# Moving the layer-norm inverse square root and shift from the Vector engine to GpSimd

A Trainium2 kernel in raw Bass, reviewed for correctness before it was run.

## The reference

~~~python
import numpy as np
import jax
import jax.numpy as jnp
def _softmax(x, axis=-1):
    return jax.nn.softmax(x, axis=axis)
def _gelu(x):
    return jax.nn.gelu(x, approximate=True)
def _silu(x):
    return jax.nn.silu(x)
def _sigmoid(x):
    return jax.nn.sigmoid(x)
def _layernorm(x, axis=-1, eps=1e-05):
    m = jnp.mean(x, axis=axis, keepdims=True)
    v = jnp.var(x, axis=axis, keepdims=True)
    return (x - m) / jnp.sqrt(v + eps)
def _scatter_add(tgt, idx, src, axis=0):
    return tgt.at[idx].add(src)
def _segment_sum(src, seg, n):
    return jax.ops.segment_sum(src, seg, n)
kernel_name = 'mk_adaln_d1_jaxref_r4_08cac4'
def setup_inputs(seed: int=0):
    np.random.seed(seed)
    _w = jnp.asarray
    def _L0_attn_setup():
        import jax, jax.numpy as jnp
        import numpy as np
        ROPE_DIM = 64
        GN_GROUPS = 32
        GN_CHANNELS = 512
        GN_EPS = 1e-05
        def rope_rotate(x):
            T = x.shape[-2]
            inv_freq = 1.0 / 10000.0 ** (jnp.arange(0, ROPE_DIM, 2, dtype=jnp.float32) / ROPE_DIM)
            freqs = jnp.arange(T, dtype=jnp.float32)[:, None] * inv_freq[None, :]
            freqs = jnp.repeat(freqs, 2, axis=-1)
            cos, sin = (jnp.cos(freqs), jnp.sin(freqs))
            xr = x[..., :ROPE_DIM]
            x1, x2 = (xr[..., 0::2], xr[..., 1::2])
            rot = jnp.stack((-x2, x1), axis=-1).reshape(xr.shape)
            xr = xr * cos + rot * sin
            return jnp.concatenate([xr, x[..., ROPE_DIM:]], axis=-1)
        def group_norm_rows(x2d, weight, bias):
            N, Cc = x2d.shape
            xg = x2d.reshape(N, GN_GROUPS, Cc // GN_GROUPS)
            mu = xg.mean(-1, keepdims=True)
            var = xg.var(-1, keepdims=True)
            xn = ((xg - mu) * jax.lax.rsqrt(var + GN_EPS)).reshape(N, Cc)
            return xn * weight + bias
        def _reference_tuple_inner(X, S_n, W_Q, hh_b, gn_weight, gn_bias):
            B, T, _ = X.shape
            Q = jax.nn.relu(rope_rotate(X @ W_Q))
            H = jnp.tanh(Q + hh_b)
            C = H.shape[-1]
            out = group_norm_rows(H.reshape(-1, C), gn_weight, gn_bias).reshape(B, T, C)
            out = jnp.swapaxes(out, -2, -1).reshape(B, T, C)
            return (out, S_n)
        key = jax.random.key(seed)
        ks = jax.random.split(key, 4)
        B, T, I, C = (2, 1024, 512, 512)
        X = jax.random.normal(ks[0], (B, T, I), dtype=jnp.float32)
        S_n = jnp.zeros((B, C), dtype=jnp.float32)
        W_Q = jax.random.normal(ks[1], (I, C), dtype=jnp.float32) / I
        hh_b = jax.random.normal(ks[2], (C,), dtype=jnp.float32) * 0.02
        gn_weight = jnp.ones((C,), dtype=jnp.float32)
        gn_bias = jnp.zeros((C,), dtype=jnp.float32)
        return {'X': X, 'S_n': S_n, 'W_Q': W_Q, 'hh_b': hh_b, 'gn_weight': gn_weight, 'gn_bias': gn_bias}
    _L0_attn_in = _L0_attn_setup()
    def _L0_ffn_setup():
        import jax, jax.numpy as jnp
        import numpy as np
        HIDDEN = 512
        INTER = 1376
        LUT_SIZE = 16
        def _ghost_linear(x, idx, lut):
            w = lut[idx]
            return jnp.einsum('bsh,oh->bso', x, w)
        key = jax.random.key(seed)
        k_x, k_lut, k_g, k_u, k_d = jax.random.split(key, 5)
        x = jax.random.normal(k_x, (2, 1024, HIDDEN), dtype=jnp.float32)
        lut = jax.random.normal(k_lut, (LUT_SIZE,), dtype=jnp.float32) * 0.02
        gate_idx = jax.random.randint(k_g, (INTER, HIDDEN), 0, LUT_SIZE, dtype=jnp.int32)
        up_idx = jax.random.randint(k_u, (INTER, HIDDEN), 0, LUT_SIZE, dtype=jnp.int32)
        down_idx = jax.random.randint(k_d, (HIDDEN, INTER), 0, LUT_SIZE, dtype=jnp.int32)
        return {'x': x, 'lut': lut, 'gate_idx': gate_idx, 'up_idx': up_idx, 'down_idx': down_idx}
    _L0_ffn_in = _L0_ffn_setup()
    _L0_c = _w((lambda *s: np.random.randn(*s).astype(np.float32) * 0.05)(2, 512))
    _L0_wmod = _w((lambda *s: np.random.randn(*s).astype(np.float32) * 0.05)(512, 6 * 512) * 512 ** (-0.5))
    _d = {'L0_attn_X': _L0_attn_in['X'], 'L0_attn_S_n': _L0_attn_in['S_n'], 'L0_attn_W_Q': _L0_attn_in['W_Q'], 'L0_attn_hh_b': _L0_attn_in['hh_b'], 'L0_attn_gn_weight': _L0_attn_in['gn_weight'], 'L0_attn_gn_bias': _L0_attn_in['gn_bias'], 'L0_ffn_lut': _L0_ffn_in['lut'], 'L0_ffn_gate_idx': _L0_ffn_in['gate_idx'], 'L0_ffn_up_idx': _L0_ffn_in['up_idx'], 'L0_ffn_down_idx': _L0_ffn_in['down_idx'], 'L0_c': _L0_c, 'L0_wmod': _L0_wmod}
    _x0 = _d['L0_attn_X']
    _d['L0_attn_X'] = jax.random.normal(jax.random.fold_in(jax.random.key(seed), 1), (2, 2048, 512), dtype=_x0.dtype)
    del _x0
    return _d
def reference(L0_attn_X, L0_attn_S_n, L0_attn_W_Q, L0_attn_hh_b, L0_attn_gn_weight, L0_attn_gn_bias, L0_ffn_lut, L0_ffn_gate_idx, L0_ffn_up_idx, L0_ffn_down_idx, L0_c, L0_wmod):
    def _L0_attn_ref(X, S_n, W_Q, hh_b, gn_weight, gn_bias):
        import jax, jax.numpy as jnp
        import numpy as np
        ROPE_DIM = 64
        GN_GROUPS = 32
        GN_CHANNELS = 512
        GN_EPS = 1e-05
        def rope_rotate(x):
            T = x.shape[-2]
            inv_freq = 1.0 / 10000.0 ** (jnp.arange(0, ROPE_DIM, 2, dtype=jnp.float32) / ROPE_DIM)
            freqs = jnp.arange(T, dtype=jnp.float32)[:, None] * inv_freq[None, :]
            freqs = jnp.repeat(freqs, 2, axis=-1)
            cos, sin = (jnp.cos(freqs), jnp.sin(freqs))
            xr = x[..., :ROPE_DIM]
            x1, x2 = (xr[..., 0::2], xr[..., 1::2])
            rot = jnp.stack((-x2, x1), axis=-1).reshape(xr.shape)
            xr = xr * cos + rot * sin
            return jnp.concatenate([xr, x[..., ROPE_DIM:]], axis=-1)
        def group_norm_rows(x2d, weight, bias):
            N, Cc = x2d.shape
            xg = x2d.reshape(N, GN_GROUPS, Cc // GN_GROUPS)
            mu = xg.mean(-1, keepdims=True)
            var = xg.var(-1, keepdims=True)
            xn = ((xg - mu) * jax.lax.rsqrt(var + GN_EPS)).reshape(N, Cc)
            return xn * weight + bias
        def _reference_tuple_inner(X, S_n, W_Q, hh_b, gn_weight, gn_bias):
            B, T, _ = X.shape
            Q = jax.nn.relu(rope_rotate(X @ W_Q))
            H = jnp.tanh(Q + hh_b)
            C = H.shape[-1]
            out = group_norm_rows(H.reshape(-1, C), gn_weight, gn_bias).reshape(B, T, C)
            out = jnp.swapaxes(out, -2, -1).reshape(B, T, C)
            return (out, S_n)
        return _reference_tuple_inner(X, S_n, W_Q, hh_b, gn_weight, gn_bias)[0]
    def _L0_ffn_ref(x, lut, gate_idx, up_idx, down_idx):
        import jax, jax.numpy as jnp
        import numpy as np
        HIDDEN = 512
        INTER = 1376
        LUT_SIZE = 16
        def _ghost_linear(x, idx, lut):
            w = lut[idx]
            return jnp.einsum('bsh,oh->bso', x, w)
        gate = _ghost_linear(x, gate_idx, lut)
        up = _ghost_linear(x, up_idx, lut)
        h = jax.nn.silu(gate) * up
        return _ghost_linear(h, down_idx, lut)
    x = L0_attn_X
    mod = (_silu(L0_c) @ L0_wmod).reshape(L0_c.shape[0], 6, 1, -1)
    sa, ca, ga, sb, cb, gb = (mod[:, 0], mod[:, 1], mod[:, 2], mod[:, 3], mod[:, 4], mod[:, 5])
    ga = (2 * (ga >= 0) - 1) * jnp.maximum(jnp.abs(ga), 0.25)
    gb = (2 * (gb >= 0) - 1) * jnp.maximum(jnp.abs(gb), 0.25)
    h = _layernorm(x, axis=-1) * (1 + ca) + sa
    x = x + ga * _L0_attn_ref(h, L0_attn_S_n, L0_attn_W_Q, L0_attn_hh_b, L0_attn_gn_weight, L0_attn_gn_bias)
    h = _layernorm(x, axis=-1) * (1 + cb) + sb
    x = x + gb * _L0_ffn_ref(h, L0_ffn_lut, L0_ffn_gate_idx, L0_ffn_up_idx, L0_ffn_down_idx)
    return x
_drawn_inputs = setup_inputs
def setup_inputs(seed=0):
    import zlib
    import numpy as np
    out = dict(_drawn_inputs(seed))
    spreads = {'L0_attn_S_n': (0.0, 0.1),
     'L0_attn_gn_weight': (1.0, 0.2),
     'L0_attn_gn_bias': (0.0, 0.341)}
    factors = {}
    for name, (base, spread) in spreads.items():
        noise = np.random.default_rng([zlib.crc32(name.encode()), seed]).standard_normal(out[name].shape)
        drawn = base * np.exp(spread * noise) if base else spread * noise
        out[name] = jnp.asarray(drawn.astype(out[name].dtype))
    for name, factor in factors.items():
        out[name] = (out[name] * factor).astype(out[name].dtype)
    return out
~~~

## The kernel before

This version passed the check below.

Parts that the change does not touch are left out, as marked.

~~~python
from contextlib import ExitStack, contextmanager
import numpy as np
import concourse.bass as bass
from concourse import mybir
F32 = mybir.dt.float32
F16 = mybir.dt.float16
I32 = mybir.dt.int32
ALU = mybir.AluOpType
ACT = mybir.ActivationFunctionType
AX = mybir.AxisListType.X
RMAX = bass.bass_isa.ReduceOp.max
P = 128
BATCH, T, C = 2, 2048, 512
BLK = 512
A = BLK // P
K = C // P
NB = T // BLK
F = 1376
J = -(-F // P)
F_LAST = F - (J - 1) * P
GRP, GSZ = 32, 16
ROPE = 64
S = 2
G = BATCH * NB // S
LUT = 16
EPS = 1e-5
RSQRT_SEED = float(0x5F3759DF)
EXP1 = float(1 << 23)
SA, CA, GA, SB, CB, GB = range(6)
NCH = 3 * J
AHEAD = 4
SUMMED = AHEAD * NB + 6
POOL_PAIRS = 2
V, HALF = LUT // 2, P // 2
SPLIT = ((0, 0), (0, 1), (1, 0))
class Steps:
    def __init__(self, eng, sem):
        self.eng, self.sem, self.base, self.n = eng, sem, 0, 0
    def mark(self, ins):
        ins.then_inc(self.sem, 1)
        self.n += 1
    def wait(self):
        self.eng.wait_ge(self.sem, self.base + self.n)
    def step(self, ins):
        self.mark(ins)
        self.wait()
    @contextmanager
    def loop(self, first, end, per):
        start = self.base + self.n
        with self.eng.Fori(first, end) as i:
            self.base, self.n = start + (i - first) * per, 0
            yield i
            assert self.n == per, self.n
        self.base, self.n = start + (end - first) * per, 0
def reach(eng, sem, value):
    if not isinstance(value, int) or value > 0:
        eng.wait_ge(sem, value)
def build(nc, x, wq, hh_b, gn_w, gn_b, lut, idx, c_t, wmod, cos, sin, out):
    x2_dram = nc.dram_tensor("x2_dram", (BATCH, NB, P, A * C), F32, kind="Internal").ap()
    bias_dram = nc.dram_tensor("bias_dram", (BATCH, P, K * C), F32, kind="Internal").ap()
# ... lines 61 to 63 left out
    with ExitStack() as ctx:
        def sb(name, shape, dt):
            return ctx.enter_context(nc.sbuf_tensor(name, shape, dt))
        def sem(name):
            return ctx.enter_context(nc.semaphore(name))
        w_all = sb("w_all", [P, 2 * NCH * BLK], F16)
        W = [w_all[:, h * NCH * BLK:(h + 1) * NCH * BLK] for h in range(2)]
        MOD_AT = (0, 8, NCH, 16, NCH + 16, NCH + 24)
        DIAG_AT = 24
# ... lines 73 to 78 left out
        H = work[:, 0:A * C].rearrange("p (a n) -> p a n", a=A)
        hq_all = work[:, A * C:2 * A * C].bitcast(F16)
        hq = [hq_all[:, h * K * BLK:(h + 1) * K * BLK].rearrange("p (k n) -> p k n", k=K) for h in range(2)]
        R = [sb(f"R{i}", [P, A * C], F32) for i in range(2)]
# ... lines 83 to 85 left out
        WQ = [sb(f"WQ{h}", [P, K, C], F16) for h in range(2)]
# ... lines 87 to 104 left out
        st = sb("st", [P, A, 6], F32)
        mv = sb("mv", [P, A, 2], F32)
        ls = sb("ls", [P, 5, A], F32)
        gs = sb("gs", [P, 4, A * GRP], F32)
        col = sb("col", [P, 16], F32)
        hd = sb("hd", [P, S, BLK], F32)
        ps = ctx.enter_context(nc.psum_tensor("ps", [P, 8 * BLK], F32))
        def bank(i):
            return ps[:, i * BLK:(i + 1) * BLK]
        GU, TB, QY = (0, 1, 2, 3), (4, 5), (6, 7)
        def part(t, i):
            return t[:, i * BLK:(i + 1) * BLK]
        onehot = [hid[i][:, 0:LUT * BLK].rearrange("p (v h n) -> p v h n", v=V, h=2) for i in range(2)]
        idx_sum = [hid[i][:, LUT * BLK:(LUT + 4) * BLK].bitcast(I32).rearrange("p (h n) -> p h n", h=2)
                   for i in range(2)]
        idx16 = [hid[i][:, (LUT + 4) * BLK:(LUT + 6) * BLK].rearrange("p (h n) -> p h n", h=2) for i in range(2)]
        bias_rows = [h2[b].rearrange("p s k n -> p (s k n)").bitcast(F32) for b in range(BATCH)]
        idx_sel = [h32[:, i].bitcast(I32) for i in range(2)]
        bit = [sq[:, i].bitcast(I32) for i in range(2)]
        mask = [xa[:, i].bitcast(I32) for i in range(3)]
        pairs = [[part(work, g) for g in range(8)], [part(R[g // 4], g % 4) for g in range(8)]]
        (c_wqmax, c_wqall, c_sq, c_isq, c_s, c_is, c_sh, c_kappa, c_kappa2, c_e, c_tmp) = \
            (col[:, i:i + 1] for i in range(11))
        def idx_loaded(w, par):
            if isinstance(w, int) and w < SUMMED:
                return 16 * (w - par) + 32
            return 8 * (w - par) + 16 + 8 * SUMMED
        x_in = sem("x_in"); x_in_h = sem("x_in_h"); rows_in = [sem("rows_in0"), sem("rows_in1")]
        wq_in = sem("wq_in"); const_in = sem("const_in"); rope_in = sem("rope_in")
        mod_in = [sem(f"mod_in{s}") for s in range(6)]
        idx_in = [sem("idx_in0"), sem("idx_in1")]
        x2_out = sem("x2_out"); x2_rest = sem("x2_rest"); y_out = [sem("y_out0"), sem("y_out1")]
        id_zero = sem("id_zero"); id_ready = sem("id_ready"); wq_all = sem("wq_all")
        dstep = sem("dstep")
        silu_c = sem("silu_c"); vec_mm = sem("vec_mm"); row_mm = sem("row_mm")
        vec_ready = sem("vec_ready"); row_ready = sem("row_ready")
        wq_max = sem("wq_max"); wq_ready = sem("wq_ready")
        ln_stats = sem("ln_stats"); xn_ready = sem("xn_ready"); xt_ready = sem("xt_ready")
        h32_ready = sem("h32_ready"); hi_ready = sem("hi_ready"); lo_ready = sem("lo_ready")
        q_ready = sem("q_ready"); q_taken = sem("q_taken"); pre_tanh = sem("pre_tanh"); tanh_ready = sem("tanh_ready")
        centered = sem("centered"); squared = sem("squared"); sq_summed = sem("sq_summed")
        g_ready = sem("g_ready"); gt_ready = sem("gt_ready"); x2_ready = sem("x2_ready")
        lut_split = sem("lut_split"); esel_ready = sem("esel_ready"); diag_ready = sem("diag_ready")
        idx_used = sem("idx_used"); idx16_ready = sem("idx16_ready")
        onehot_ready = sem("onehot_ready"); w_sum = sem("w_sum")
        bias_rows_ready = sem("bias_rows_ready"); bias_out = sem("bias_out"); rows_added = [sem("rows_added0"), sem("rows_added1")]
        bit_ready = sem("bit_ready"); w_hi = sem("w_hi"); pool_pairs = sem("pool_pairs")
        pairs_ready = sem("pairs_ready"); w_built = sem("w_built")
        gu_ready = sem("gu_ready"); silu_ready = sem("silu_ready"); hd_ready = sem("hd_ready")
        hid_hi_ready = sem("hid_hi_ready"); hid_ready = sem("hid_ready")
        y_ready = sem("y_ready"); o_ready = sem("o_ready")
        block = ctx.enter_context(nc.Block())
        SELECT_AFTER = [u * 7 // 4 for u in range(NCH - SUMMED)]
        LN_A = [0, 1, 2, 3, 8, 9, 10, 11]
        LN_B = [4, 5, 6, 7, 12, 13, 14, 15]
        R_A = [0, 1, 2, 3, 6, 7, 8, 9]
        R_D = [4, 5, 10, 11, 12, 13, 14, 15]
        @block.sync
        def _(sp):
            def load_x(src, m, tile=xa):
                reach(sp, xt_ready, K * m if tile is xa else 0)
                sp.dma_start(tile[:], src).then_inc(x_in if tile is xa else x_in_h, 16)
            def load_idx(w, par):
                if isinstance(w, int) and w < SUMMED:
                    reach(sp, idx16_ready, w - 1)
                    for d in range(2):
                        sp.dma_start(idx_sum[par][d * HALF:(d + 1) * HALF],
                                     idx[w].rearrange("(h p) n -> p h n", h=2)).then_inc(idx_in[par], 16)
                else:
                    reach(sp, idx_used, w - 1 - SUMMED)
                    sp.dma_start(idx_sel[par], idx[w] if isinstance(w, int) else
                                 idx[bass.ds(w, 1)].squeeze(0)).then_inc(idx_in[par], 16)
            def load_rows(r, src):
                sp.dma_start(R[r].rearrange("p (q n) -> p q n", q=A), src).then_inc(rows_in[r], 16)
            def rows_of_block(b, q):
                return x.rearrange("b (m p q) n -> b q p m n", p=P, q=A)[b, q]
            def x2_of_block(b, q):
                return x2_dram.rearrange("b m p (q n) -> b q p m n", q=A)[b, q]
            sp.dma_start(cT[:], c_t).then_inc(const_in, 16)
            sp.dma_start(lutS[:], lut.partition_broadcast(P)).then_inc(const_in, 16)
            sp.dma_start(hhS[:], hh_b.partition_broadcast(P)).then_inc(const_in, 16)
            sp.dma_start(gnw[:], gn_w).then_inc(const_in, 16)
            sp.dma_start(gnb[:], gn_b).then_inc(const_in, 16)
# ... lines 188 to 208 left out
            for q in range(NB):
                if q == 0:
                    store_bias(0)
                if q + 1 < NB:
                    load_x(x_toks[0, q + 1], q + 1)
                    reach(sp, x2_out, 16 * q)
                    load_rows((q + 1) % 2, rows_of_block(0, q + 1))
                last = q == NB - 1
# ... lines 217 to 228 left out
            sp.wait_ge(x2_out, 16 * NB)
            load_x(x2_rows[0, 0], LN_B[0])
            load_idx(AHEAD * (NB + 1) - 1, 1)
            sp.wait_ge(x2_rest, 16 * (K - 1))
            load_x(x2_rows[0, 1], LN_B[1], H)
            for w in range(AHEAD * (NB + 1), SUMMED):
                load_idx(w, w % 2)
            sp.wait_ge(lo_ready, K * (LN_B[1] + 1))
            for w in (SUMMED, SUMMED + 1):
                load_idx(w, w % 2)
# ... lines 239 to 242 left out
            def load_ffn_block(blk):
                load_x(x2_rows[blk // NB, blk % NB], LN_B[blk])
            def out_rows_of(g, s, first):
                blk = g * S + s
# ... lines 247 to 250 left out
            def down_io(g):
                for s in range(S):
# ... lines 253 to 255 left out
                    if g == 0 and s == 1:
                        load_x(x_toks[1, 0], LN_A[NB])
                    if g == 1 and s == 1:
                        load_ffn_block(3 * S)
# ... lines 260 to 265 left out
            for g in range(G):
# ... lines 267 to 269 left out
                if g == 1:
                    for q in range(NB):
# ... lines 272 to 275 left out
                        if q + 1 < NB:
                            load_x(x_toks[1, q + 1], LN_A[n] + 1)
                            if q == 0:
                                sp.wait_ge(y_out[R_A[n + 1] % 2], 16 * A)
                            reach(sp, x2_out, 16 * n)
                            load_rows(R_A[n + 1] % 2, rows_of_block(1, q + 1))
                        sp.wait_ge(x2_ready, K * (n + 1))
                        sp.dma_start(x2_of_block(1, q), R[R_A[n] % 2].rearrange("p (q n) -> p q n", q=A)) \
                          .then_inc(x2_out, 16)
                    sp.wait_ge(x2_out, 16 * BATCH * NB)
                    load_ffn_block(2 * S)
                for s in range(S):
                    load_down_rows(g, s)
                down_io(g)
            for r in range(2):
                sp.wait_ge(y_out[r], 16 * A * BATCH * NB // 2)
        @block.gpsimd
        def _(pool):
            nc.gpsimd.memset(ident[:], 0.0).then_inc(id_zero, 1)
            pool.wait_ge(id_zero, 1)
            nc.gpsimd.affine_select(out=ident[:], in_=ident[:], compare_op=ALU.not_equal, fill=1.0, base=0,
                                    pattern=[[-1, P]], channel_multiplier=1).then_inc(id_ready, 1)
            pool.wait_ge(id_ready, 1)
            nc.gpsimd.tensor_tensor(esel[:], ident[:, 0:HALF], ident[:, HALF:P], ALU.add).then_inc(esel_ready, 1)
            pool.wait_ge(esel_ready, 1)
            pool.wait_ge(lut_split, 1)
            for h in range(2):
                for v_ in range(V):
                    ins = nc.gpsimd.tensor_scalar(diag[:, v_, h * HALF:(h + 1) * HALF], esel[:],
                                                  lutQ[:, h, v_:v_ + 1], None, ALU.mult)
            ins.then_inc(diag_ready, 1)
            pool.wait_ge(wq_max, 1)
            nc.gpsimd.partition_all_reduce(c_wqall, c_wqmax, P, RMAX).then_inc(wq_all, 1)
            def split_lo(m, hi, lo):
                for k in range(K):
                    pool.wait_ge(hi_ready, K * m + k + 1)
                    nc.gpsimd.tensor_tensor(lo[:, k], h32[:, k % 2], hi[:, k], ALU.subtract).then_inc(lo_ready, 1)
            def some_pairs(w, par):
                pool.wait_ge(bit_ready, w - SUMMED + 1)
                pool.wait_ge(w_built, w - 1)
                for g in range(POOL_PAIRS):
                    ins = nc.gpsimd.tensor_scalar(pairs[par][g], bit[par], lutD[:, g:g + 1],
                                                  lutS[:, 2 * g:2 * g + 1], ALU.mult, ALU.add)
                ins.then_inc(pool_pairs, 1)
            def table_lo(w, par):
                pool.wait_ge(w_hi, w - SUMMED + 1)
                hi, lo = (W[h][:, bass.ds(w * BLK, BLK)] for h in range(2))
                nc.gpsimd.tensor_tensor(lo, pairs[par][0], hi, ALU.subtract).then_inc(w_built, 1)
            def add_bias_rows(n, b):
                r = R_A[n] % 2
                pool.wait_ge(rows_in[r], 16 * (R_A[n] // 2 + 1))
                pool.wait_ge(bias_out, 16 * (b + 1))
                nc.gpsimd.dma_start(R[r][:], bias_dram[b], accum_op=ALU.add).then_inc(rows_added[r], 16)
            split_lo(0, hq[0], hq[1])
            for q in range(NB - 1):
                add_bias_rows(q, 0)
                split_lo(q + 1, hq[0], hq[1])
            add_bias_rows(NB - 1, 0)
            split_lo(LN_B[0], h2[0][:, 0], h2[1][:, 0])
            split_lo(LN_B[1], h2[0][:, 1], h2[1][:, 1])
            some_pairs(SUMMED, SUMMED % 2)
            w = SUMMED
            for u in range(S * J):
                at = u * BLK
                pool.wait_ge(hid_hi_ready, u + 1)
                nc.gpsimd.tensor_tensor(hid[1][:, at:at + BLK], hd[:, u % S], hid[0][:, at:at + BLK],
                                        ALU.subtract).then_inc(hid_ready, 1)
                if u in SELECT_AFTER and w + 1 < NCH:
                    some_pairs(w + 1, (w + 1) % 2)
                if u in SELECT_AFTER:
                    table_lo(w, w % 2)
                    w += 1
            for g in range(G):
                if g == 1:
                    split_lo(LN_A[NB], hq[0], hq[1])
                    for n in range(NB, 2 * NB):
                        add_bias_rows(n, 1)
                        if n + 1 < 2 * NB:
                            split_lo(LN_A[n + 1], hq[0], hq[1])
                if g + 1 < G:
                    for s in range(S):
                        split_lo(LN_B[(g + 1) * S + s], h2[0][:, s], h2[1][:, s])
        @block.scalar
        def _(act):
            def norm(m, x_=xa):
                act.wait_ge(ln_stats, m + 1)
                for a in range(A):
                    ins = nc.scalar.activation(x_[:, a], x_[:, a], ACT.Identity,
                                               bias=ls[:, 3, a:a + 1], scale=ls[:, 2, a:a + 1])
                ins.then_inc(xn_ready, 1)
            def affine(m, scale, shift, b, dest, dest_free, banks=TB, halves=(0, 1)):
                for k2 in (2 * h for h in halves):
                    for k in (k2, k2 + 1):
                        act.wait_ge(xt_ready, K * m + k + 1)
                        reach(act, lo_ready, K * m + max(k - 1, 0))
                        nc.scalar.activation(h32[:, k % 2], bank(banks[k % len(banks)]), ACT.Identity,
                                             bias=vec[:, shift, k, b:b + 1], scale=vec[:, scale, k, b:b + 1]) \
                          .then_inc(h32_ready, 1)
                    for k in (k2, k2 + 1):
                        act.wait_ge(h32_ready, K * m + k + 1)
                        if k == 0:
                            dest_free()
                        nc.scalar.activation(dest[:, k], h32[:, k % 2], ACT.Copy).then_inc(hi_ready, 1)
            def tanh(n, a):
                act.wait_ge(pre_tanh, A * n + a + 1)
                nc.scalar.activation(H[:, a], H[:, a], ACT.Tanh, scale=c_isq).then_inc(tanh_ready, 1)
            def square(n, a):
                act.wait_ge(centered, A * n + a + 1)
                reach(act, sq_summed, A * n + max(a - 1, 0))
                nc.scalar.activation(sq[:, a % 2], H[:, a], ACT.Square).then_inc(squared, 1)
            def silu(g, j, s):
                u = (g * J + j) * S + s
                act.wait_ge(gu_ready, u + 1)
                reach(act, hd_ready, u - 1)
                nc.scalar.activation(sg[:, s], bank(GU[2 * s]), ACT.Silu, scale=c_is).then_inc(silu_ready, 1)
            def hid_hi(g, j, s):
# ... lines 392 to 395 left out
            def half_idx(w, par):
                reach(act, onehot_ready, w - 1)
                act.wait_ge(idx_in[par], (w - par) * 16 + 32)
                nc.scalar.activation(idx16[par], idx_sum[par], ACT.Identity, bias=shift[:]).then_inc(idx16_ready, 1)
# ... lines 400 to 425 left out
            act.wait_ge(vec_ready, 1)
            affine(0, CA, SA, 0, hq[0], lambda: None)
            act.wait_ge(row_ready, 1)
            make_bias(0)
# ... lines 430 to 465 left out
            summed_out(w + 2, 0)
            norm(LN_B[0])
            affine(LN_B[0], CB, SB, 0, h2[0][:, 0], lambda: None)
            norm(LN_B[1], H)
            for h in range(2):
                affine(LN_B[1], CB, SB, 0, h2[0][:, 1], lambda: None, halves=(h,))
                summed_out(w + 3 + h, 1 - h)
            summed_out(w + 5, 1)
# ... lines 474 to 488 left out
            for g in range(G):
                if g == 1:
                    norm(LN_A[NB])
                    gate_units(g, 0, 1)
                    affine(LN_A[NB], CA, SA, 1, hq[0], lambda: None)
                    gate_units(g, 1, 2)
                    def attn_unit_silu(q, i):
# ... lines 496 to 498 left out
                    def attn_block(q, last):
                        n, m = NB + q, LN_A[NB] + q
                        tanh(n, 0); tanh(n, 1); square(n, 0); tanh(n, 2); square(n, 1)
                        if not last:
# ... lines 503 to 521 left out
                if g + 1 < G:
                    for s in range(S):
                        blk = (g + 1) * S + s
                        norm(LN_B[blk])
                        affine(LN_B[blk], CB, SB, blk // NB, h2[0][:, s], lambda: None, GU)
        @block.vector
        def _(dve):
            steps = Steps(dve, dstep)
            step = steps.step
            v = nc.vector
            def alone():
                v.memset(col[:, 15:16], 0.0)
            def rsqrt(x_, t_, y_, masks_par=None):
                steps.mark(v.tensor_scalar(y_.bitcast(I32), x_.bitcast(I32), -0.5, RSQRT_SEED, ALU.mult, ALU.add))
                for i in range(9):
                    if masks_par is not None and i < V:
                        entry_mask(masks_par, i)
                    steps.wait()
                    if i % 3 == 0:
                        ins = v.tensor_tensor(t_, y_, y_, ALU.mult)
                    elif i % 3 == 1:
                        ins = v.scalar_tensor_tensor(t_, t_, -0.5, x_, ALU.mult, ALU.mult)
                    else:
                        ins = v.scalar_tensor_tensor(y_, t_, 1.5, y_, ALU.add, ALU.mult)
                    steps.mark(ins)
                steps.wait()
            def stats(m, x_=xa):
                if x_ is xa:
                    late = not isinstance(m, int) or m > LN_B[1]
                    dve.wait_ge(x_in, 16 * m + (0 if late else 16))
                else:
                    dve.wait_ge(x_in_h, 16)
                for a in range(A):
                    ins = v.bn_stats(st[:, a], x_[:, a])
                step(ins)
                alone()
                for a in range(A):
                    ins = v.bn_aggr(mv[:, a], st[:, a])
                step(ins)
                reach(dve, xn_ready, m)
                step(v.tensor_scalar(ls[:, 0], mv[:, :, 1], EPS, None, ALU.add))
                rsqrt(ls[:, 0], ls[:, 1], ls[:, 2])
                v.scalar_tensor_tensor(ls[:, 3], mv[:, :, 0], -1.0, ls[:, 2], ALU.mult, ALU.mult) \
                 .then_inc(ln_stats, 1)
            def rope_relu(n, q, a):
                reach(dve, pre_tanh, A * n + a)
                dve.wait_ge(q_ready, A * n + a + 1)
                Q = bank(QY[a % 2])
                half = ROPE // 2
                at = (q * A + a) * half
                cs, sn = cosT[:, bass.ds(at, half)], sinT[:, bass.ds(at, half)]
                Qr = Q[:, 0:ROPE].rearrange("p (i e) -> p e i", e=2)
                rot2 = gs2[:, 0:ROPE].rearrange("p (i e) -> p e i", e=2)
                tmp2 = gs2[:, ROPE:2 * ROPE].rearrange("p (i e) -> p e i", e=2)
                both = lambda t: t.unsqueeze(1).broadcast_to((P, 2, half))
                v.tensor_tensor(rot2, Qr, both(cs), ALU.mult)
                step(v.tensor_tensor(tmp2, Qr, both(sn), ALU.mult))
                v.tensor_tensor(rot2[:, 0], rot2[:, 0], tmp2[:, 1], ALU.subtract)
                step(v.tensor_tensor(rot2[:, 1], rot2[:, 1], tmp2[:, 0], ALU.add))
                v.scalar_tensor_tensor(H[:, a, ROPE:], Q[:, ROPE:], 0.0, hhS[:, ROPE:], ALU.max, ALU.add) \
                 .then_inc(q_taken, 1)
                v.scalar_tensor_tensor(H[:, a, 0:ROPE], gs2[:, 0:ROPE], 0.0, hhS[:, 0:ROPE],
                                       ALU.max, ALU.add).then_inc(pre_tanh, 1)
            def center(n, a):
                dve.wait_ge(tanh_ready, A * n + a + 1)
                Hg = H[:, a].rearrange("p (g e) -> p g e", e=GSZ)
                sums = gs[:, 0, a * GRP:(a + 1) * GRP]
                step(v.tensor_reduce(sums, Hg, axis=AX, op=ALU.add))
                v.scalar_tensor_tensor(Hg, sums.unsqueeze(2).broadcast_to((P, GRP, GSZ)), -1.0 / GSZ, Hg,
                                       ALU.mult, ALU.add) \
                 .then_inc(centered, 1)
            def sum_squares(n, a):
                dve.wait_ge(squared, A * n + a + 1)
                v.tensor_reduce(gs[:, 1, a * GRP:(a + 1) * GRP], sq[:, a % 2].rearrange("p (g e) -> p g e", e=GSZ),
                                axis=AX, op=ALU.add).then_inc(sq_summed, 1)
            def group_scale(n, b, masks_par=None):
                dve.wait_ge(sq_summed, A * n + A)
                step(v.tensor_scalar(gs[:, 1], gs[:, 1], 1.0 / GSZ, EPS, ALU.mult, ALU.add))
                rsqrt(gs[:, 1], gs[:, 2], gs[:, 3], masks_par)
                r = gs[:, 3].rearrange("p (a g) -> p a g", a=A)
                ga = vec[:, GA, :, b].unsqueeze(2).broadcast_to((P, A, GRP))
                step(v.tensor_tensor(r, r, ga, ALU.mult))
                Hg = H.rearrange("p a (g e) -> p (a g) e", e=GSZ)
                v.tensor_tensor(Hg, Hg, gs[:, 3].unsqueeze(2).broadcast_to((P, A * GRP, GSZ)), ALU.mult) \
                 .then_inc(g_ready, 1)
            def residual(n, r):
                dve.wait_ge(rows_added[r], 16 * (n // 2 + 1))
                for k in range(K):
                    Rk = R[r][:, k * C:(k + 1) * C]
                    dve.wait_ge(gt_ready, K * n + k + 1)
                    v.scalar_tensor_tensor(Rk, bank(TB[k % 2]), gnw[:, k:k + 1], Rk, ALU.mult, ALU.add) \
                     .then_inc(x2_ready, 1)
            def masks(w, par):
# ... lines 615 to 617 left out
            def masks_free(w):
                reach(dve, w_sum, w - 1)
                dve.wait_ge(idx16_ready, w + 1)
            def entry_mask(par, v_):
                ins = v.tensor_scalar(onehot[par][:, v_], idx16[par], float(v_), None, ALU.is_equal)
                if v_ == V - 1:
                    ins.then_inc(onehot_ready, 1)
            def low_bit(w, par):
                dve.wait_ge(idx_in[par], idx_loaded(w, par))
                v.tensor_scalar(bit[par], idx_sel[par], 1, None, ALU.bitwise_and).then_inc(bit_ready, 1)
            def build_chunk(w, par, more=True):
                for i in range(3):
                    ins = v.tensor_scalar(mask[i], idx_sel[par], 2 << i, None, ALU.bitwise_and)
                ins.then_inc(idx_used, 1)
                if more:
# ... lines 633 to 637 left out
                for level, span in ((0, 1), (1, 2), (2, 4)):
                    alone()
                    for at in range(0, 8, 2 * span):
                        ins = v.copy_predicated(g[at], mask[level], g[at + span])
                    step(ins)
                v.tensor_scalar(W[0][:, bass.ds(w * BLK, BLK)], g[0], 1.0, None, ALU.mult).then_inc(w_hi, 1)
            def hidden(g, j, s):
                u = (g * J + j) * S + s
                reach(dve, hid_ready, u - 1)
                dve.wait_ge(silu_ready, u + 1)
                v.scalar_tensor_tensor(hd[:, s], bank(GU[2 * s + 1]), c_kappa, sg[:, s], ALU.mult, ALU.mult) \
                 .then_inc(hd_ready, 1)
            def hid_lo(g, j, s):
# ... lines 651 to 654 left out
            def down_out(g, s, q, b, par):
                d = (g * S + s) * A + q
                r = R_D[g * S + s] % 2
                dve.wait_ge(y_ready, d + 1)
                step(v.scalar_tensor_tensor(hd[:, par], bank(QY[par]), c_kappa2, gbB[:, b], ALU.mult, ALU.mult))
                Rq = R[r][:, bass.ds(q * C, C)]
                v.tensor_tensor(Rq, hd[:, par], Rq, ALU.add).then_inc(o_ready, 1)
            dve.wait_ge(const_in, 80)
            gs2 = gs[:, 2]
            def magnitude(dst, src):
                step(v.tensor_scalar(dst.bitcast(I32), src.bitcast(I32), 0x7FFFFFFF, None, ALU.bitwise_and))
            def exponent(dst, src, lowest, highest):
                step(v.tensor_scalar(dst.bitcast(I32), src.bitcast(I32), 0x7F800000, None, ALU.bitwise_and))
                step(v.tensor_scalar(dst.bitcast(I32), dst.bitcast(I32), lowest * EXP1, highest * EXP1,
                                     ALU.max, ALU.min))
            def field(dst, src, times, plus):
                step(v.tensor_scalar(dst.bitcast(I32), src.bitcast(I32), float(times), plus * EXP1,
                                     ALU.mult, ALU.add))
            tmp16 = gs[:, 0, 0:LUT]
            magnitude(tmp16, lutS[:])
            step(v.tensor_reduce(c_tmp, tmp16, axis=AX, op=ALU.max))
            exponent(c_e, c_tmp, 60, 186)
            field(c_s, c_e, -1, 264)
            field(c_is, c_s, -1, 254)
            field(c_sh, c_e, -2, 374)
            field(c_tmp, c_sh, -1, 254)
            step(v.tensor_tensor(c_kappa, c_is, c_sh, ALU.mult))
            step(v.tensor_tensor(c_kappa2, c_is, c_tmp, ALU.mult))
            step(v.tensor_scalar(lutS[:], lutS[:], c_s, None, ALU.mult))
            lp = lutS.rearrange("p (g e) -> p e g", e=2)
            v.tensor_tensor(lutD[:], lp[:, 1], lp[:, 0], ALU.subtract)
            step(v.tensor_scalar(lut16[:], lutS[:], 1.0, None, ALU.mult))
            step(v.tensor_scalar(lutH[:, 0], lut16[:], 1.0, None, ALU.mult))
            step(v.tensor_tensor(lutH[:, 1], lutS[:], lutH[:, 0], ALU.subtract))
            for d in range(2):
                v.memset(shift[d * HALF:(d + 1) * HALF], -float(d * V))
# ... lines 691 to 701 left out
            field(c_isq, c_sq, -1, 254)
            v.tensor_scalar(hhS[:], hhS[:], c_sq, None, ALU.mult)
            step(v.tensor_scalar(wq_s, wq_f32, c_sq, None, ALU.mult))
            step(v.tensor_scalar(WQ[0].rearrange("p k n -> p (k n)"), wq_s, 1.0, None, ALU.mult))
            v.tensor_tensor(WQ[1].rearrange("p k n -> p (k n)"), wq_s, WQ[0].rearrange("p k n -> p (k n)"),
                            ALU.subtract).then_inc(wq_ready, 1)
            vps = bank(QY[1])[:, 0:5 * K * BATCH].rearrange("p (s k b) -> p s k b", s=5, k=K)
            gate_ps = bank(GU[3])[:, 0:5 * K * BATCH].rearrange("p (s k b) -> p s k b", s=5, k=K)
            def gate_of(dst, src, tmp, tmp2):
                v.tensor_scalar(tmp, src, 0.0, 2.0, ALU.is_ge, ALU.mult)
                magnitude(tmp2, src)
                step(v.tensor_scalar(tmp2, tmp2, 0.25, None, ALU.max))
                return v.scalar_tensor_tensor(dst, tmp, 1.0, tmp2, ALU.subtract, ALU.mult)
            dve.wait_ge(vec_mm, 1)
            v.tensor_copy(vec[:, SA], vps[:, SA])
            v.tensor_scalar(vec[:, CA], vps[:, CA], 1.0, None, ALU.add).then_inc(vec_ready, 1)
            dve.wait_ge(rope_in, 32)
            def gates_of_attn():
                dve.wait_ge(vec_mm, 2)
                flat = lambda t: t.rearrange("p k b -> p (k b)")
                step(gate_of(flat(vec[:, GA]), flat(gate_ps[:, GA]), gs[:, 3, 0:K * BATCH],
                             gs[:, 3, K * BATCH:2 * K * BATCH]))
                for b in range(BATCH):
                    dve.wait_ge(row_mm, b + 1)
                    step(gate_of(gaB[:, b], bank(GU[b]), hd[:, 0], hd[:, 1]))
                    ins = v.memset(col[:, 14:15], 0.0)
                ins.then_inc(row_ready, 1)
            masks(0, 0)
            gates_of_attn()
            def scales_of_ffn():
                dve.wait_ge(vec_mm, 3)
                v.tensor_copy(vec[:, SB], vps[:, SB])
                v.tensor_scalar(vec[:, CB], vps[:, CB], 1.0, None, ALU.add).then_inc(vec_ready, 1)
            def attn_block(q, half, last):
                w = AHEAD * q
# ... lines 737 to 762 left out
            masks(w + 2, 0)
            stats(LN_B[0])
            masks(w + 3, 1)
            stats(LN_B[1], H)
            masks(w + 4, 0)
            masks(w + 5, 1)
            for b in range(BATCH):
                dve.wait_ge(row_mm, BATCH + b + 1)
                step(gate_of(gbB[:, b], bank(QY[b]), hd[:, 0], hd[:, 1]))
            low_bit(SUMMED, SUMMED % 2)
            w = SUMMED
# ... lines 774 to 782 left out
            def gate_units(g, first, end):
                with steps.loop(first, end, 0) as j:
                    for s in range(S):
                        hidden(g, j, s)
                        hid_lo(g, j, s)
            for g in range(G):
                b = g * S // NB
                if g == 1:
                    stats(LN_A[NB])
                    gate_units(g, 0, 2)
                    def attn_hidden(q, i):
# ... lines 794 to 796 left out
                    def attn_block(q, half, last):
                        n, m = NB + q, LN_A[NB] + q
                        rope_relu(n, q, 0); rope_relu(n, q, 1); center(n, 0); rope_relu(n, q, 2); center(n, 1)
                        if not last:
# ... lines 801 to 816 left out
                for s in range(S):
                    blk, nxt = g * S + s, (g + 1) * S + s
                    if g + 1 < G:
                        stats(LN_B[nxt])
                    dve.wait_ge(hid_ready, (g + 1) * J * S)
                    dve.wait_ge(rows_in[R_D[blk] % 2], 16 * (R_D[blk] // 2 + 1))
                    with steps.loop(0, A // 2, 2) as i:
                        for par in range(2):
                            down_out(g, s, 2 * i + par, b, par)
        @block.tensor
        def _(pe):
            def transpose_x(m, a_blocks, x_=xa, banks=TB):
                pe.wait_ge(xn_ready, m + 1)
                for k in range(K):
                    if k == 0:
                        reach(pe, h32_ready, K * m)
                        reach(pe, x2_ready, K * a_blocks)
                    if k >= len(banks):
# ... lines 835 to 948 left out
            for g in range(G):
                if g == 0:
                    for s in range(S):
                        pe.wait_ge(lo_ready, K * (LN_B[s] + 1))
                        gate_up(g, 0, s)
                    with pe.Fori(1, J) as j:
# ... lines 955 to 958 left out
                else:
                    pe.wait_ge(lo_ready, K * (LN_B[S * g + 1] + 1))
                if g == 1:
                    gate_up(g, 0, 0)
# ... lines 963 to 994 left out
_INS = {"x": "L0_attn_X", "wq": "L0_attn_W_Q", "hh_b": "L0_attn_hh_b", "lut": "L0_ffn_lut", "wmod": "L0_wmod"}
# ... lines 996 to 1010 left out
def kernel(**inputs):
# ... lines 1012 to 1020 left out
    aps = {k: nc.dram_tensor(f"{k}_dram", v.shape, mybir.dt.from_np(v.dtype), kind="ExternalInput").ap()
           for k, v in a.items()}
    out = nc.dram_tensor("out_dram", (BATCH, T, C), F32, kind="ExternalOutput").ap()
# ... lines 1024 to 1027 left out
~~~

## The change

The change takes the layer-norm scalar chain (variance plus epsilon, bit-trick seed, three Newton steps, negated mean times scale) off the busy Vector queue and runs it on GpSimd as `ln_scale(m)`. Vector keeps `bn_stats` and `bn_aggr` and announces the moments through a new semaphore, `ln_moments`. GpSimd orders its own dependent steps with `pstep` and raises `ln_stats` when scale and shift are ready for the Scalar engine's `norm`. The `ln_scale` calls are placed in the GpSimd stream so that each one runs before the work that depends on its block.

~~~diff
--- before.py
+++ after.py
@@ -134,9 +134,9 @@
         mod_in = [sem(f"mod_in{s}") for s in range(6)]
         idx_in = [sem("idx_in0"), sem("idx_in1")]
         x2_out = sem("x2_out"); x2_rest = sem("x2_rest"); y_out = [sem("y_out0"), sem("y_out1")]
         id_zero = sem("id_zero"); id_ready = sem("id_ready"); wq_all = sem("wq_all")
-        dstep = sem("dstep")
+        dstep = sem("dstep"); pstep = sem("pstep"); ln_moments = sem("ln_moments")
         silu_c = sem("silu_c"); vec_mm = sem("vec_mm"); row_mm = sem("row_mm")
         vec_ready = sem("vec_ready"); row_ready = sem("row_ready")
         wq_max = sem("wq_max"); wq_ready = sem("wq_ready")
         ln_stats = sem("ln_stats"); xn_ready = sem("xn_ready"); xt_ready = sem("xt_ready")
@@ -153,8 +153,9 @@
         gu_ready = sem("gu_ready"); silu_ready = sem("silu_ready"); hd_ready = sem("hd_ready")
         hid_hi_ready = sem("hid_hi_ready"); hid_ready = sem("hid_ready")
         y_ready = sem("y_ready"); o_ready = sem("o_ready")
         block = ctx.enter_context(nc.Block())
+        LN_STEPS = 15
         SELECT_AFTER = [u * 7 // 4 for u in range(NCH - SUMMED)]
         LN_A = [0, 1, 2, 3, 8, 9, 10, 11]
         LN_B = [4, 5, 6, 7, 12, 13, 14, 15]
         R_A = [0, 1, 2, 3, 6, 7, 8, 9]
@@ -305,8 +306,25 @@
                                                   lutQ[:, h, v_:v_ + 1], None, ALU.mult)
             ins.then_inc(diag_ready, 1)
             pool.wait_ge(wq_max, 1)
             nc.gpsimd.partition_all_reduce(c_wqall, c_wqmax, P, RMAX).then_inc(wq_all, 1)
+            def ln_scale(m):
+                steps = Steps(pool, pstep)
+                steps.base = LN_STEPS * m
+                var, sq_, y, shift_ = (ls[:, i] for i in range(4))
+                pool.wait_ge(ln_moments, m + 1)
+                reach(pool, xn_ready, m)
+                steps.step(nc.gpsimd.tensor_scalar(var, mv[:, :, 1], EPS, None, ALU.add))
+                steps.step(nc.gpsimd.tensor_scalar(y.bitcast(I32), var.bitcast(I32), -0.5, RSQRT_SEED,
+                                                   ALU.mult, ALU.add))
+                for _ in range(3):
+                    steps.step(nc.gpsimd.tensor_tensor(sq_, y, y, ALU.mult))
+                    steps.step(nc.gpsimd.tensor_tensor(sq_, sq_, var, ALU.mult))
+                    steps.step(nc.gpsimd.tensor_scalar(sq_, sq_, -0.5, 1.5, ALU.mult, ALU.add))
+                    steps.step(nc.gpsimd.tensor_tensor(y, sq_, y, ALU.mult))
+                steps.step(nc.gpsimd.tensor_tensor(shift_, mv[:, :, 0], y, ALU.mult))
+                nc.gpsimd.tensor_scalar(shift_, shift_, -1.0, None, ALU.mult).then_inc(ln_stats, 1)
+                assert steps.n == LN_STEPS
             def split_lo(m, hi, lo):
                 for k in range(K):
                     pool.wait_ge(hi_ready, K * m + k + 1)
                     nc.gpsimd.tensor_tensor(lo[:, k], h32[:, k % 2], hi[:, k], ALU.subtract).then_inc(lo_ready, 1)
@@ -325,14 +343,18 @@
                 r = R_A[n] % 2
                 pool.wait_ge(rows_in[r], 16 * (R_A[n] // 2 + 1))
                 pool.wait_ge(bias_out, 16 * (b + 1))
                 nc.gpsimd.dma_start(R[r][:], bias_dram[b], accum_op=ALU.add).then_inc(rows_added[r], 16)
+            ln_scale(0)
             split_lo(0, hq[0], hq[1])
             for q in range(NB - 1):
+                ln_scale(q + 1)
                 add_bias_rows(q, 0)
                 split_lo(q + 1, hq[0], hq[1])
             add_bias_rows(NB - 1, 0)
+            ln_scale(LN_B[0])
             split_lo(LN_B[0], h2[0][:, 0], h2[1][:, 0])
+            ln_scale(LN_B[1])
             split_lo(LN_B[1], h2[0][:, 1], h2[1][:, 1])
             some_pairs(SUMMED, SUMMED % 2)
             w = SUMMED
             for u in range(S * J):
@@ -346,15 +368,19 @@
                     table_lo(w, w % 2)
                     w += 1
             for g in range(G):
                 if g == 1:
+                    ln_scale(LN_A[NB])
                     split_lo(LN_A[NB], hq[0], hq[1])
                     for n in range(NB, 2 * NB):
+                        if n + 1 < 2 * NB:
+                            ln_scale(LN_A[n + 1])
                         add_bias_rows(n, 1)
                         if n + 1 < 2 * NB:
                             split_lo(LN_A[n + 1], hq[0], hq[1])
                 if g + 1 < G:
                     for s in range(S):
+                        ln_scale(LN_B[(g + 1) * S + s])
                         split_lo(LN_B[(g + 1) * S + s], h2[0][:, s], h2[1][:, s])
         @block.scalar
         def _(act):
             def norm(m, x_=xa):
@@ -554,16 +580,12 @@
                 for a in range(A):
                     ins = v.bn_stats(st[:, a], x_[:, a])
                 step(ins)
                 alone()
+                reach(dve, ln_stats, m)
                 for a in range(A):
                     ins = v.bn_aggr(mv[:, a], st[:, a])
-                step(ins)
-                reach(dve, xn_ready, m)
-                step(v.tensor_scalar(ls[:, 0], mv[:, :, 1], EPS, None, ALU.add))
-                rsqrt(ls[:, 0], ls[:, 1], ls[:, 2])
-                v.scalar_tensor_tensor(ls[:, 3], mv[:, :, 0], -1.0, ls[:, 2], ALU.mult, ALU.mult) \
-                 .then_inc(ln_stats, 1)
+                ins.then_inc(ln_moments, 1)
             def rope_relu(n, q, a):
                 reach(dve, pre_tanh, A * n + a)
                 dve.wait_ge(q_ready, A * n + a + 1)
                 Q = bank(QY[a % 2])
~~~

## The check

The check is the build for the chip, then a run in the instruction-level simulator with its race detector on. The run must end, and the outputs must be finite and agree with the reference within bounds. The ways it can end:

A. it passes
B. a data race: two accesses to the same memory (SBUF, PSUM or DRAM) that nothing orders, a PSUM bank conflict among them
C. a semaphore race: a wait that different increments can meet, or an increment or clear that is not ordered with a wait and can change what the wait sees
D. deadlock or hang: instructions wait on each other for ever, whether the build finds the cycle, the simulator stops, or the run times out
E. NaN or inf turns up in an output or on the way
F. wrong values: finite, but they differ from the reference by more than the check allows
G. a read of memory that was never written or still holds another tile's data, or an access out of bounds
H. the build refuses the kernel: no space, an operand or instruction that the hardware rules do not allow, or a check of the builder such as low-precision accumulation
I. the chip stops the program with an error

## The review, before the run

**Step counts on GpSimd.** `ln_scale` makes 1 + 1 + 3·4 + 1 = 15 steps, which equals `LN_STEPS`. The last instruction raises only `ln_stats`. The base `LN_STEPS * m` needs calls in the order m = 0..15. The stream gives 0; 1, 2, 3; 4, 5; 6, 7; 8; 9, 10, 11; 12, 13; 14, 15. This is safe.

**`ls`.** GpSimd writes it, and ACT `norm` reads rows 2 and 3. `norm` waits for `ln_stats` ≥ m+1, and the next write waits on `reach(pool, xn_ready, m)`. Every dependent GpSimd step has its own wait. Safe.

**`mv`.** `bn_aggr` writes it, and GpSimd reads it in steps 1 and 15. `ln_moments` orders write before read. `reach(dve, ln_stats, m)` ahead of the next `bn_aggr` orders reads before overwrite. Safe.

**`xa` and `H`.** ACT normalises in place after `ln_stats`. That follows `ln_moments`, which follows the step on `bn_stats`. Safe.

**Deadlock.**
- `ln_scale(q+1)` stands before `add_bias_rows(q, 0)`, and `residual(q)` needs that add. The second batch uses the same order, where `stats(m + 1)` stands early in the block.
- `split_lo(m)` before `ln_scale(m+1)` needs only `affine(m)`, which ACT issues before `norm(m+1)`.
- `ln_scale(6)` follows the 22-unit hidden loop, whose inputs all precede `norm(6)` on ACT.
- No cycle was found.

**Numerics and operands.** The Newton formula is unchanged. The int32 seed `tensor_scalar` is the form Vector used. GpSimd's ordinary elementwise path computes in fp32, and `some_pairs` already runs a two-op `tensor_scalar` on int32 input. No PSUM operand appears.

**Build.** `Steps.loop` asserts its step count, and `stats` now makes 1 step instead of 13. The visible loops (`per` 0 and 2) do not contain `stats`. A hidden Vector loop around it would fail the assert, so a small risk remains. The new wait also stands directly before `bn_aggr`, after `alone()`.

**`st`, the least trusted place.** The old code had `step(ins)` after `bn_aggr`. That ordered the chain's read of `mv`, and it also ensured the reads of `st` had finished before the next `stats` wrote `st`. The new code has only `ins.then_inc(ln_moments, 1)`. The new `reach(dve, ln_stats, m)` stands after the next `bn_stats`, so it protects `mv` and not `st`.

Between most calls another `step` covers this: `rope_relu`, `center`, `group_scale`, `down_out` or `gate_of`. One pair has none: `stats(LN_B[0])`, `masks(w + 3, 1)`, `stats(LN_B[1], H)`, that is m = 4 then 5. The waits in between are:
- `w_sum` ≥ 18 and `idx16_ready` ≥ 20, taking w = 16. `half_idx(19)` must precede `norm(5)` on ACT, and no such call is visible between `norm(4)` and `norm(5)`, so it precedes `norm(4)`. Neither wait implies that `bn_aggr` for m = 4 finished.
- `x_in_h` ≥ 16. That load waits on the x2 stores and on earlier index traffic, not on `ln_stats` or `ln_moments`.

So Vector's reads of `st` for m = 4 and its writes of `st` for m = 5 share an engine, and no semaphore orders them. The kernel elsewhere guards exactly such same-engine write-after-read hazards. `reach(dve, pre_tanh, A * n + a)` in `rope_relu` makes Vector wait on its own increment only to reuse `gs2`. This suggests that the race detector does not accept program order alone. Eight mask instructions lie between the accesses, so values would probably be right, but the ordering edge is missing. If the detector accepts in-order reads before later writes, the kernel passes.

A 0.31, B 0.53, C 0.01, D 0.03, E 0.01, F 0.03, G 0.01, H 0.06, I 0.01

Forecast: B

## The result

The version failed with a data race.

~~~text
RaceCondition: Single-core race (core 0)
WRITE(st) without proper synchronization with prior op READ(st) which is DVE instruction #453, but this WRITE is only synchronized with DVE instructions through #451.
Prior Instruction I-3237 : DVE BNStatsAggregate wait:S[ln_stats]>=4 out=[dt.float32@mv_set:[[8, 128], [1, 2]]] in=[dt.float32@st_set:[[24, 128], [1, 6]]] 
Current Instruction I-3252 : DVE BNStats wait:S[x_in_h]>=16 out=[dt.float32@st_set:[[24, 128], [1, 6]]] in=[dt.float32@work_set:[[4096, 128], [1, 512]]] 
~~~

## The repair

A later version passed the same check. Against the failing version:

~~~diff
--- before.py
+++ after.py
@@ -571,18 +571,19 @@
                         ins = v.scalar_tensor_tensor(y_, t_, 1.5, y_, ALU.add, ALU.mult)
                     steps.mark(ins)
                 steps.wait()
             def stats(m, x_=xa):
                 if x_ is xa:
                     late = not isinstance(m, int) or m > LN_B[1]
                     dve.wait_ge(x_in, 16 * m + (0 if late else 16))
                 else:
                     dve.wait_ge(x_in_h, 16)
+                reach(dve, ln_moments, m)
                 for a in range(A):
                     ins = v.bn_stats(st[:, a], x_[:, a])
                 step(ins)
                 alone()
                 reach(dve, ln_stats, m)
                 for a in range(A):
                     ins = v.bn_aggr(mv[:, a], st[:, a])
                 ins.then_inc(ln_moments, 1)
             def rope_relu(n, q, a):
~~~

## Why

**The fault.** The change takes `step(ins)` off the `bn_aggr` loop in `stats` and puts `ins.then_inc(ln_moments, 1)` in its place. The old line marked the last `bn_aggr` and made Vector wait for it at once. That ordered `mv` for the old chain. It also guaranteed that the reads of `st` were over before Vector reached the next `stats` call. The new line only signals GpSimd, and Vector goes on.

The wait that was added, `reach(dve, ln_stats, m)`, stands after the next `v.bn_stats(st[:, a], x_[:, a])`. It protects `mv` from the next `bn_aggr`, but it comes too late to protect `st` from the next `bn_stats`.

**How the message comes about.** The prior instruction waits for `S[ln_stats]>=4`, so it belongs to `stats(LN_B[0])`, where `m` is 4. That wait stands just before the `bn_aggr` loop, so this is the first `bn_aggr`. The current instruction waits for `S[x_in_h]>=16` and reads `work_set`, which is where `H` lies. It is therefore the first `bn_stats` of `stats(LN_B[1], H)`, where `m` is 5.

Counting back from #453 through the memset of `alone()` gives #451 as the last `bn_stats` of `m` = 4. This reading of the numbers is inferred, but it fits: `step(ins)` after `bn_stats` is the last point Vector waited for on itself. Everything from the first `bn_aggr` onward lies beyond it.

Between the two calls stands only `masks(w + 3, 1)`. Its body is left out; `masks_free`, the printed helper that it presumably calls, waits on `w_sum` and `idx16_ready`. The later call then waits on `x_in_h`, which a DMA raises. The tool reports that nothing Vector waited for reaches #453.

Where the call sites are printed in full, other neighbouring `stats` calls have a `step` between them. Examples are `step(gate_of(gbB[:, b], ...))` after `m` = 5, and `down_out` in the loop over `g`. Such a step follows the `bn_aggr` in the same queue, and its wait covers it.

**The repair.** One line is added: `reach(dve, ln_moments, m)` before the `bn_stats` loop. Before call `m`, `m` earlier calls have each raised `ln_moments` once, on their last `bn_aggr`. For `m` = 5, Vector waits for 5, and the fifth increment is the one after the reads of `st` at `m` = 4. For `m` = 0, `reach` emits nothing.

It cannot deadlock by itself, because the awaited increments stand earlier in Vector's own queue. It is a real ordering edge from the last reader to the next writer, so it removes the missing order and does not merely hide the report. The repaired version passed the same check. No other line changed, so `ln_scale`, `LN_STEPS` and the placement of the GpSimd calls needed no correction.

Moving `reach(dve, ln_stats, m)` above `bn_stats` should also order the accesses, since GpSimd raises `ln_stats` only after waiting for `ln_moments`. It would make Vector wait for the whole chain (not run).

**Not settled.** The report shows one pair. Some Vector code inside the attention blocks is left out, so it is not shown whether a further pair would have been reported after this one. No values from the failing version are shown.

## On a chip

Harm on a chip looks unlikely, and nothing shown measures this case. The VectorE page of the Trainium skill describes a pipeline drain after each Vector operation but adds that a next operation that is not held starts earlier, and its measured stale results are reads just behind a write; here an old read precedes a later write in one in-order queue, with mask work between. The checker objects because no semaphore proves the order.

## The review in hindsight

The review was right and named the buffer, the two calls and the removed edge. The deciding step was to ask what else `step(ins)` had ordered besides `mv`, and then to see that `reach(dve, ln_stats, m)` "stands after the next `bn_stats`, so it protects `mv` and not `st`". It then looked for a pair of calls with no other `step` between them, found `m` = 4 then 5, and checked that `w_sum`, `idx16_ready` and `x_in_h` carry no edge back.

It judged program order unlikely to be enough, without claiming certainty, by pointing to `reach(dve, pre_tanh, A * n + a)`, a wait by Vector on its own increment. One small weakness is that "Eight mask instructions lie between the accesses" is inferred from `V` and `entry_mask`, since the body of `masks` is not printed. The forecast did not rest on it.

## What to carry to other kernels

When a change replaces a wait on an engine's own work with a signal to another engine, list every buffer the old wait covered, inputs as well as outputs. The removed wait may have been the only edge between the last read of a scratch buffer and its next write on the same engine, and between two Vector compute instructions, as here, this race detector does not accept program order in its place. Check that the new wait stands before the first instruction that overwrites the buffer, and test it on the two closest calls with the least work between them.
